# A change to a kernel

A Trainium2 kernel in Tile. Each change is traced through the code before it is run; then its result is given, and at the end why.

## The inputs

From the reference program:

~~~python
kernel_name = 'mk_prb_d2_jaxref_r4_c920f0'
~~~

The reference program's inputs, by name, type and shape:

~~~text
L0_attn_x: float32 [8, 512, 256]
L0_attn_W_in: float32 [1024, 256]
L0_attn_conv_w: float32 [512, 1, 4]
L0_attn_conv_b: float32 [512]
L0_attn_W_xproj: float32 [48, 512]
L0_attn_W_dt: float32 [512, 16]
L0_attn_b_dt: float32 [512]
L0_attn_A_log: float32 [512, 16]
L0_attn_D_param: float32 [512]
L0_attn_W_out: float32 [256, 512]
L0_ffn_w_gate: float32 [704, 256]
L0_ffn_w_up: float32 [704, 256]
L0_ffn_w_down: float32 [256, 704]
L1_attn_w_qkv: float32 [768, 256]
L1_attn_b_qkv: float32 [768]
L1_attn_w_out: float32 [256, 256]
L1_attn_b_out: float32 [256]
L1_ffn_wqkv: float32 [2, 256, 1536]
L1_ffn_q_scale: float32 [2, 64]
L1_ffn_k_scale: float32 [2, 64]
L1_ffn_wo: float32 [2, 512, 256]
L1_ffn_ln_g: float32 [2, 256]
L1_ffn_ln_b: float32 [2, 256]
L1_ffn_w1: float32 [2, 256, 1364]
L1_ffn_b1: float32 [2, 1364]
L1_ffn_w2: float32 [2, 682, 256]
L1_ffn_b2: float32 [2, 256]
~~~

## The kernel

This version passes the check below. Parts that the changes do not touch are left out, as marked.

~~~python
from contextlib import ExitStack
import concourse.bass as bass
import concourse.tile as tile
from concourse import mybir
from concourse.masks import make_identity
from concourse._compat import with_exitstack
FP = mybir.dt.float32
BF = mybir.dt.bfloat16
AF = mybir.ActivationFunctionType
ALU = mybir.AluOpType
AX = mybir.AxisListType
PSUM = bass.MemoryType.PSUM
DRAM = bass.MemoryType.DRAM
P = 128
NB, L, D = 8, 512, 256
NT = L // P
KC = D // P
DI, NS, DR = 512, 16, 16
NC = DI // P
FI = 704
FB = 88
QB = 16
NI = (FI + P - 1) // P
NH, HD, HP = 16, 16, 32
LH, LD = 8, 64
IN = LH * LD
DEPTH = 2
HID = 682
NHC = (HID + P - 1) // P
EPS = 1e-5
MASKED = -1e30
@with_exitstack
def tile_kernel(ctx: ExitStack, tc: tile.TileContext, a: dict, out: bass.AP):
    nc = tc.nc
    pe, dve, act, pool, sp = nc.tensor, nc.vector, nc.scalar, nc.gpsimd, nc.sync
    flip = [0]
    def evac(dst, src):
        flip[0] ^= 1
        if flip[0]:
            dve.tensor_copy(dst, src)
        else:
            act.copy(dst, src)
    def rsqrt(dst, var, eps):
        act.activation(dst, var, AF.Sqrt, bias=eps)
        dve.reciprocal(dst, dst)
    def layernorm(x, xn, sm):
        st = sm.tile([P, NT, 6], FP, tag="ln_st", name="ln_st")
        mv = sm.tile([P, NT, 2], FP, tag="ln_mv", name="ln_mv")
        rs = sm.tile([P, NT], FP, tag="ln_rs", name="ln_rs")
        for t in range(NT):
            dve.bn_stats(st[:, t, :], x[:, t, :])
            dve.bn_aggr(mv[:, t, :], st[:, t, :])
        rsqrt(rs, mv[:, :, 1], eps_t)
        for t in range(NT):
            dve.tensor_scalar(
                xn[:, t, :], x[:, t, :], mv[:, t, 0:1], rs[:, t : t + 1], ALU.subtract, ALU.mult
            )
    def to_channels(x, dst, ptr, tag="tr"):
        for k in range(KC):
            ps = ptr.tile([P, L], FP, tag=tag, name="ps_tr")
            for t in range(NT):
                pe.transpose(ps[:, t * P : (t + 1) * P], x[:, t, k * P : (k + 1) * P], ident)
            evac(dst[:, k, :], ps)
    def fp4(src, dst, p, f, q, sm):
        n = f // QB
        amax = sm.tile([P, FI // QB], FP, tag="q_amax", name="q_amax")[:p, :n]
        sc = sm.tile([P, FI // QB], FP, tag="q_sc", name="q_sc")[:p, :n]
        r = sm.tile([P, FI // QB], FP, tag="q_r", name="q_r")[:p, :n]
        v = q.tile([P, FI], FP, tag="q_v", name="q_v")[:p, :f]
        m = q.tile([P, FI], BF, tag="q_m", name="q_m")[:p, :f]
        def blocks(x):
            return x.rearrange("p (n b) -> p n b", b=QB)
        def spread(x):
            return x.unsqueeze(2).to_broadcast([p, n, QB])
        dve.tensor_reduce(amax, blocks(src), AX.X, ALU.max, apply_absolute_value=True)
# ... lines 76 to 84 left out
    const = ctx.enter_context(tc.tile_pool(name="const", bufs=1))
    dram = ctx.enter_context(tc.tile_pool(name="dram", bufs=2, space=DRAM))
    ident = const.tile([P, P], FP, name="ident")
    make_identity(nc, ident)
    eps_t = const.tile([P, 1], FP, name="eps_t")
    pool.memset(eps_t, EPS)
    def load(p, src, shape, name, eng=sp):
        t = p.tile(shape, FP, name=name)
        eng.dma_start(t, src)
        return t
    def chunks(w):
        return w.rearrange("(k p) n -> p k n", p=P)
    x1_d = [dram.tile([P, NT, D], FP, tag=f"x1_{b}", bufs=1, name=f"x1_{b}") for b in range(NB)]
    with ExitStack() as s0:
        w0 = s0.enter_context(tc.tile_pool(name="w0", bufs=1))
        w1 = s0.enter_context(tc.tile_pool(name="io0", bufs=2))
        sm = s0.enter_context(tc.tile_pool(name="sm0", bufs=3))
        one = s0.enter_context(tc.tile_pool(name="one0", bufs=1))
        rot = s0.enter_context(tc.tile_pool(name="rot0", bufs=3))
        q = s0.enter_context(tc.tile_pool(name="q0", bufs=2))
        pmm = s0.enter_context(tc.tile_pool(name="pmm0", bufs=4, space=PSUM))
        pda = s0.enter_context(tc.tile_pool(name="pda0", bufs=2, space=PSUM))
        py = s0.enter_context(tc.tile_pool(name="py0", bufs=1, space=PSUM))
        def load_x(b):
            t = w1.tile([P, NT, D], FP, tag="x", name=f"x_{b}")
            sp.dma_start(t, a["x"][b].rearrange("(t p) d -> p t d", p=P))
            return t
# ... lines 112 to 123 left out
        w_g = w0.tile([P, KC, FI], FP, name="w_g")
        w_u = w0.tile([P, KC, FI], FP, name="w_u")
        w_d = w0.tile([P, NI, D], FP, name="w_d")
        for name, dst in (("w_gate", w_g), ("w_up", w_u)):
            src = a[name].rearrange("(j p) d -> p j d", p=FB)
            for j in range(0, FI // FB, 2):
                raw = q.tile([P, FI], FP, tag="q_src", name="q_src")[:FB, : 2 * D]
                act.dma_start(raw.rearrange("p (j d) -> p j d", j=2), src[:, j : j + 2, :])
                fp4(raw, raw, FB, 2 * D, q, sm)
                ps = pmm.tile([P, L], FP, tag="mm", name="ps_w")
# ... lines 134 to 144 left out
        def inner_to_partitions(src, dst):
            for c0, c1 in ((0, 4), (4, NI)):
                ps = pmm.tile([P, L], FP, tag="mm", name="ps_i")
                for c in range(c0, c1):
                    n = min(P, FI - c * P)
                    pe.transpose(ps[:n, (c - c0) * P : (c - c0 + 1) * P], src[:, c * P : c * P + n], ident)
                full = c1 - c0 - (c1 * P > FI)
                evac(dst[:, c0 : c0 + full, :], ps[:, : full * P].rearrange("p (c n) -> p c n", n=P))
                if c0 + full < c1:
                    n = FI - (c1 - 1) * P
                    evac(dst[:n, c1 - 1, :], ps[:n, full * P : (full + 1) * P])
        for r in range(D // P):
            raw = q.tile([P, FI], FP, tag="q_src", name="q_src")
# ... lines 158 to 160 left out
        for b in range(NB):
            x = x_next
            xn = one.tile([P, NT, D], FP, tag="xn", name="xn")
            layernorm(x, xn, sm)
            xt = one.tile([P, KC, L], FP, tag="xt", name="xt")
# ... lines 166 to 168 left out
            u = w1.tile([P, NC, L], FP, tag="u", name="u")
            for c in range(NC):
                ps = pmm.tile([P, L], FP, tag="mm", name="ps_in")
# ... lines 172 to 175 left out
                cv = rot.tile([P, L], FP, tag="t0", name="cv")
# ... lines 177 to 184 left out
            ps = pmm.tile([P, L], FP, tag="mm", name="ps_xp")
# ... lines 186 to 189 left out
            xd = w1.tile([DR + 2 * NS, L], FP, tag="xd", name="xd")
            act.copy(xd, ps[: DR + 2 * NS, :])
            bc_d = dram.tile([2 * NS, L], FP, tag="bc_d", name="bc_d")
            sp.dma_start(bc_d, xd[DR:, :])
            delta = one.tile([P, NC, L], FP, tag="delta", name="delta")
            du = one.tile([P, NC, L], FP, tag="du", name="du")
            for c in range(NC):
                ps = pmm.tile([P, L], FP, tag="mm", name="ps_dt")
                pe.matmul(ps, w_dt[:, c * P : (c + 1) * P], xd[:DR, :], start=True, stop=True)
                e = rot.tile([P, L], FP, tag="t0", name="e")
                w = rot.tile([P, L], FP, tag="t1", name="w")
                act.activation(e, ps, AF.Abs, bias=b_dt[:, c : c + 1])
                act.activation(delta[:, c, :], ps, AF.Relu, bias=b_dt[:, c : c + 1])
                act.activation(e, e, AF.Exp, scale=-1.0)
                dve.tensor_scalar(w, e, 1.0, None, ALU.add)
                dve.scalar_tensor_tensor(e, w, 1.0, e, ALU.subtract, ALU.subtract)
                act.activation(w, w, AF.Ln)
                pool.tensor_tensor(w, w, e, ALU.subtract)
                pool.tensor_tensor(delta[:, c, :], delta[:, c, :], w, ALU.add)
                pool.tensor_tensor(du[:, c, :], delta[:, c, :], u[:, c, :], ALU.mult)
            xs = w1.tile([P, NT, D], FP, tag="xs", name="xs")
            xq = one.tile([P, NT, D], FP, tag="xq", name="xq")
            for t in range(0, NT, 2):
                fp4(
                    xn[:, t : t + 2, :].rearrange("p t d -> p (t d)"),
                    xq[:, t : t + 2, :].rearrange("p t d -> p (t d)"),
                    P, 2 * D, q, sm,
                )
            xqt = one.tile([P, KC, L], FP, tag="xqt", name="xqt")
            to_channels(xq, xqt, pmm, "mm")
            for t in range(NT):
                h = q.tile([P, FI], FP, tag="q_src", name="h")
                n = FI // 2
                for half in range(2):
                    cols = slice(half * n, (half + 1) * n)
                    pg = pmm.tile([P, L], FP, tag="mm", name="ps_g")
# ... lines 226 to 230 left out
                    pu = pmm.tile([P, L], FP, tag="mm", name="ps_u")
                    for k in range(KC):
# ... lines 233 to 235 left out
                        )
                    act.activation(h[:, cols], pg[:, :n], AF.Silu)
                    dve.tensor_tensor(h[:, cols], h[:, cols], pu[:, :n], ALU.mult)
                fp4(h, h, P, FI, q, sm)
                ht = q.tile([P, NI, P], FP, tag="ht", name="ht")
                inner_to_partitions(h, ht)
                ps = pmm.tile([P, L], FP, tag="mm", name="ps_d")
# ... lines 243 to 248 left out
            for c0 in range(0, NC, 2):
                ys = [py.tile([P, L], FP, tag=f"y{i}", name=f"y{i}") for i in range(2)]
                for n in range(NS):
                    bc = rot.tile([P, 2, L], FP, tag="bc", name="bc")
# ... lines 253 to 256 left out
                    for i in range(2):
                        c = c0 + i
                        da = pda.tile([P, L], FP, tag="da", name="da")
                        act.activation(da, delta[:, c, :], AF.Exp, scale=a_neg[:, c, n : n + 1])
                        hh = rot.tile([P, L], FP, tag="h", bufs=4, name="hh")
                        dve.tensor_tensor(hh, du[:, c, :], bc[:, 0, :], ALU.mult)
# ... lines 263 to 265 left out
                for i in range(2):
                    c = c0 + i
                    ps = pmm.tile([P, L], FP, tag="mm", name="ps_z")
                    for k in range(KC):
# ... lines 270 to 273 left out
                    z = rot.tile([P, L], FP, tag="t1", name="z")
                    act.activation(z, ps, AF.Silu)
                    dve.scalar_tensor_tensor(
                        u[:, c, :], u[:, c, :], d_par[:, c : c + 1], ys[i], ALU.mult, ALU.add
                    )
                    pool.tensor_tensor(u[:, c, :], u[:, c, :], z, ALU.mult)
            for t in range(NT):
                ps = pmm.tile([P, L], FP, tag="mm", name="ps_o")
# ... lines 282 to 286 left out
                dve.tensor_tensor(xs[:, t, :], xs[:, t, :], ps[:, :D], ALU.add)
            act.dma_start(x1_d[b], xs)
    with ExitStack() as s1:
        w0 = s1.enter_context(tc.tile_pool(name="w1", bufs=1))
        w1 = s1.enter_context(tc.tile_pool(name="io1", bufs=2))
        sm = s1.enter_context(tc.tile_pool(name="sm1", bufs=3))
        one = s1.enter_context(tc.tile_pool(name="one1", bufs=1))
        rot = s1.enter_context(tc.tile_pool(name="rot1", bufs=2))
        pmm = s1.enter_context(tc.tile_pool(name="pmm1", bufs=6, space=PSUM))
        po = s1.enter_context(tc.tile_pool(name="po1", bufs=2, space=PSUM))
        def load_x1(b):
            t = w1.tile([P, NT, D], FP, tag="x1", name=f"x1s_{b}")
            sp.dma_start(t, x1_d[b])
            return t
        x1_next = load_x1(0)
        def weights(tag, shape, src):
            t = one.tile(shape, FP, tag=tag, name=tag)
            sp.dma_start(t, src)
            return t
        wq = load(w0, chunks(a["wq"]), [P, KC, NH * HP], "wq")
        wk = load(w0, chunks(a["wk"]), [P, KC, NH * HP], "wk")
        wv = load(w0, chunks(a["wv"]), [P, KC, NH * HP], "wv")
        bq = load(w0, a["bq"], [P, 4], "bq")
        bk = load(w0, a["bk"], [P, 4], "bk")
        bv = load(w0, a["bv"].unsqueeze(0).to_broadcast([P, NH * HP]), [P, NH * HP], "bv")
        wao = load(w0, chunks(a["wao"]), [P, KC, D], "wao")
        bsum = load(w0, a["bao"].unsqueeze(0).to_broadcast([P, D]), [P, D], "bsum")
        b2l = rot.tile([P, L], FP, tag="rv", bufs=1, name="b2l")[:, :D]
        sp.dma_start(b2l, a["b2"][DEPTH - 1].unsqueeze(0).to_broadcast([P, D]))
        pool.tensor_tensor(bsum, bsum, b2l, ALU.add)
        nms = [w0.tile([P, 4, P], FP, name=f"nm{i}") for i in range(2)]
        for nm in nms:
            pool.memset(nm, 0.0)
        identb = w0.tile([P, P], BF, name="identb")
        dve.tensor_copy(identb, ident)
        ones = w0.tile([P, P], FP, name="ones")
        pool.memset(ones, 1.0 / D)
        raw = rot.tile([P, L], FP, tag="rv", bufs=1, name="raw_mask")[:, : 2 * P]
        raw = raw.rearrange("p (m n) -> p m n", n=P)
        sp.dma_start(raw, a["mask"].rearrange("m p n -> p m n"))
        msk = [w0.tile([P, 4, P], BF, name=f"mask{w}") for w in range(2)]
# ... lines 328 to 331 left out
        for l in range(DEPTH):
            tab = weights("tab", [P, 4, NT, LD], a["rotary"])
            for i, name in ((0, "q_scale"), (2, "k_scale")):
                qs = sm.tile([P, LD], FP, tag="qs", bufs=2, name="qs")
                sp.dma_start(qs, a[name][l].unsqueeze(0).to_broadcast([P, LD]))
                if i == 0:
                    dve.tensor_scalar(qs, qs, 8.0, None, ALU.mult)
                hd = LD // 2
                for t in range(NT):
# ... lines 341 to 343 left out
            tab_d.append(dram.tile([P, 4, NT, LD], FP, tag=f"tab_{l}", bufs=1, name=f"tab_{l}"))
            sp.dma_start(tab_d[l], tab)
            lng.append(load(w0, a["lng"][l], [P, KC], f"lng{l}"))
            lnb.append(load(w0, a["lnb"][l], [P, KC], f"lnb{l}"))
            b1.append(load(w0, a["b1"][l], [P, 2, NHC], f"b1{l}"))
            b2c.append(load(w0, a["b2c"][l], [P, KC], f"b2c{l}"))
        S0 = 8
        def stream(name):
            s = w1.tile([P, KC, L + S0], FP, tag="s", bufs=4, name=name)
            pool.memset(s[:, 1, S0 - 1 : S0], 0.0)
            return s
        def shifted(s, k, t0=0, n=L):
            at = S0 + t0 - (k == 1)
            return s[:, k, at : at + n]
        def softmax_t(ps, g, nk):
            nm = sm.tile([P, 4], FP, tag="nm", name="nm")
            rs = sm.tile([P, 4], FP, tag="rs", name="rs")
            dve.tensor_reduce(nm[:, :g], ps.rearrange("p (g n) -> p g n", g=g), AX.X, ALU.max, negate=True)
            pr = rot.tile([P, L], FP, tag="prt", bufs=6, name="pr")
            for i in range(g):
                act.activation(
                    pr[:, i * nk : (i + 1) * nk], ps[:, i * nk : (i + 1) * nk], AF.Exp,
                    bias=nm[:, i : i + 1], accum_out=rs[:, i : i + 1],
                )
            dve.reciprocal(rs[:, :g], rs[:, :g])
            for i in range(g):
                dve.tensor_scalar(
                    pr[:, i * nk : (i + 1) * nk], pr[:, i * nk : (i + 1) * nk], rs[:, i : i + 1], None, ALU.mult
                )
            pt = pmm.tile([P, L], FP, tag="mm", name="pt")
            for j in range(4):
                pe.transpose(pt[:, j * P : (j + 1) * P], pr[:, j * P : (j + 1) * P], ident)
            prt = rot.tile([P, L], FP, tag="prt", bufs=6, name="prt")
            evac(prt, pt)
            return prt
        def av(jobs, keys, v, width, o):
            nkt = len(keys)
            for i in range(len(jobs[0][1])):
                for j in range(nkt):
                    for prt, heads in jobs:
                        h = heads[i]
                        r, c = h * width % P, h * width // P
                        pe.matmul(
                            o[r : r + width, c * P : (c + 1) * P],
                            v[:, keys[j], h * width : (h + 1) * width],
                            prt[:, (i * nkt + j) * P : (i * nkt + j + 1) * P],
                            start=(j == 0), stop=(j == nkt - 1),
                        )
        for b in range(NB):
            x1 = x1_next
            xn = one.tile([P, NT, D], FP, tag="xn", name="xn")
            layernorm(x1, xn, sm)
            s = stream("s0")
            to_channels(xn, s[:, :, S0:], pmm, "mm")
            if b + 1 < NB:
                x1_next = load_x1(b + 1)
            qt = one.tile([P, 4, L], FP, tag="bqt", name="qt")
            kt = one.tile([P, 4, L], FP, tag="bkt", name="kt")
            v = one.tile([P, NT, IN], FP, tag="bv", name="v")
            for dst, wt, bias, sc in ((qt, wq, bq, 0.25), (kt, wk, bk, 1.0)):
                for c in range(4):
                    ps = pmm.tile([P, L], FP, tag="mm", name="ps_qk")
                    for k in range(KC):
                        pe.matmul(
                            ps, wt[:, k, c * P : (c + 1) * P], s[:, k, S0:],
                            start=(k == 0), stop=(k == KC - 1),
                        )
                    dve.tensor_scalar(dst[:, c, :], ps, bias[:, c : c + 1], sc, ALU.add, ALU.mult)
            for t in range(NT):
                ps = pmm.tile([P, L], FP, tag="mm", name="ps_v")
                for k in range(KC):
                    pe.matmul(
                        ps, s[:, k, S0 + t * P : S0 + (t + 1) * P], wv[:, k, :],
                        start=(k == 0), stop=(k == KC - 1),
                    )
                dve.tensor_tensor(v[:, t, :], ps, bv, ALU.add)
            def rows(g, n=HP):
                return slice(g * HP, g * HP + n)
            def both(x, j):
                return x.rearrange("p (j n) -> p j n", n=P)[:, 0 : j + 1 : j, :]
            def halves(x, i):
                return x[:, 2 * i * P : 2 * (i + 1) * P].rearrange("p (j n) -> p j n", n=P)
            for w in (1, 2, 3, 0):
                nm = nms[w % 2]
                for c0 in range(0, 4, 1 if w == 0 else 2):
                    banks = [pmm.tile([P, L], FP, tag="mm", name="ps_s") for g in range(4)]
                    for i in range(1 if w == 0 else 2):
                        c = c0 + i
                        for g in range(4):
                            q_ = qt[rows(g, HD), c, w * P : (w + 1) * P]
                            k_ = kt[rows(g, HD), c, :]
                            if w == 0:
                                pe.matmul(banks[g], q_, k_, start=True, stop=True)
                            else:
                                pe.matmul(halves(banks[g], i), q_, both(k_, w), start=True, stop=True)
                    for g in range(4):
                        at = g * HP + HD
                        if w == 0:
                            dve.tensor_reduce(nm[:, c0, at : at + 1], banks[g], AX.X, ALU.max, negate=True)
                        else:
                            dve.tensor_reduce(
                                nm[:, c0 : c0 + 2, at], banks[g].rearrange("p (i n) -> p i n", i=2),
                                AX.X, ALU.max, negate=True,
                            )
                pt = pmm.tile([P, L], FP, tag="mm", name="pt_nm")
                for c in range(4):
                    pe.transpose(pt[:, c * P : (c + 1) * P], nm[:, c, :], ident)
                qw = qt[:, :, w * P : (w + 1) * P]
                dve.tensor_tensor(qw, qw, pt.rearrange("p (c n) -> p c n", n=P), ALU.add)
            ot = one.tile([P, 4, L], FP, tag="bot", name="ot")
            for c0 in (0, 2):
                o = [po.tile([P, L], FP, tag="o", name="o") for i in range(2)]
                for j in range(NT):
                    for c in ((c0, c0 + 1) if j == 0 else (c0,)):
                        banks = [pmm.tile([P, L], FP, tag="mm", name="ps_st") for g in range(4)]
                        heads = [c] if j == 0 else [c, c + 1]
                        for i, c1 in enumerate(heads):
                            for g in range(4):
                                k_ = kt[rows(g), c1, j * P : (j + 1) * P]
                                q_ = qt[rows(g), c1, :]
                                if j == 0:
                                    pe.matmul(banks[g], k_, q_, start=True, stop=True)
                                else:
                                    pe.matmul(halves(banks[g], i), k_, both(q_, j), start=True, stop=True)
                        pts = []
                        for g in range(4):
                            pt = rot.tile([P, L], FP, tag="prt", bufs=6, name="pt_e")
                            act.activation(pt, banks[g], AF.Exp)
                            pts.append(pt)
                        for i, c1 in enumerate(heads):
                            for g in range(4):
                                h = 4 * c1 + g
                                v_ = v[:, j, h * HP : (h + 1) * HP]
                                dst = o[c1 - c0][rows(g), :]
                                if j == 0:
                                    pe.matmul(dst, v_, pts[g], start=True, stop=False)
                                else:
                                    pe.matmul(
                                        both(dst, j), v_, halves(pts[g], i), start=False, stop=(j == NT - 1)
                                    )
                for i in range(2):
                    evac(ot[:, c0 + i, :], o[i])
            for t in range(NT):
                ps = pmm.tile([P, L], FP, tag="mm", name="pt_o")
                for c in range(4):
                    pe.transpose(ps[:, c * P : (c + 1) * P], ot[:, c, t * P : (t + 1) * P], ident)
                ph = ps.rearrange("p (h d) -> p h d", d=HP)
                rs = sm.tile([P, NH], FP, tag="rs", name="rs")
                dve.reciprocal(rs, ph[:, :, HD])
                on = rot.tile([P, D], FP, tag="on", name="on")
# ... lines 494 to 497 left out
                ps = pmm.tile([P, L], FP, tag="mm", name="pt_on")
                for k in range(KC):
                    pe.transpose(ps[:, k * P : (k + 1) * P], on[:, k * P : (k + 1) * P], ident)
                ont = rot.tile([P, KC, P], FP, tag="ot", name="ont")
                evac(ont, ps[:, : KC * P].rearrange("p (k n) -> p k n", n=P))
                ps = pmm.tile([P, L], FP, tag="mm", name="ps_ao")
                for k in range(KC):
                    pe.matmul(ps[:, :D], ont[:, k, :], wao[:, k, :], start=(k == 0), stop=(k == KC - 1))
                dve.tensor_tensor(x1[:, t, :], x1[:, t, :], ps[:, :D], ALU.add)
                pool.tensor_tensor(x1[:, t, :], x1[:, t, :], bsum, ALU.add)
            for l in range(DEPTH):
                wqkv = weights("wqkv", [P, KC, 3 * IN], chunks(a["wqkv"][l]))
                tab = weights("tab", [P, 4, NT, LD], tab_d[l])
                wo = weights("wo", [P, IN // P, D], chunks(a["wo"][l]))
                wf1 = weights("wf1", [P, KC, 2 * HID], chunks(a["wf1"][l]))
                wf2 = weights("wf2", [P, NHC, D], chunks(a["wf2"][l]))
                qt = one.tile([P, IN // P, L], FP, tag="qt", name="lqt")
                kt = one.tile([P, IN // P, L], FP, tag="kt", name="lkt")
                v = one.tile([P, NT, IN], FP, tag="v", name="lv")
                hd = LD // 2
                for t in range(NT):
                    sq = rot.tile([P, 2, LH, LD], FP, tag="sq", bufs=1, name="sq")
                    r1 = rot.tile([P, 2, LH, LD], FP, tag="r1", name="r1")
                    r2 = rot.tile([P, 2, LH, LD], FP, tag="r2", bufs=1, name="r2")
                    for i in range(3):
                        ps = pmm.tile([P, L], FP, tag="mm", name="ps_qkv")
# ... lines 524 to 528 left out
                        if i == 2:
                            act.copy(v[:, t, :], ps)
                            continue
                        ph = ps.rearrange("p (h d) -> p h d", d=LD)
                        def row(at, cols):
                            x = tab[:, 2 * i + at, t, cols]
                            return x.unsqueeze(1).to_broadcast([P, LH, x.shape[1]])
                        act.activation(sq[:, i], ph, AF.Square)
                        dve.tensor_tensor(r1[:, i], ph, row(0, slice(0, LD)), ALU.mult)
                        dve.tensor_tensor(r2[:, i, :, :hd], ph[:, :, hd:], row(1, slice(0, hd)), ALU.mult)
                        dve.tensor_tensor(r2[:, i, :, hd:], ph[:, :, :hd], row(1, slice(hd, LD)), ALU.mult)
                    ss = sm.tile([P, 2 * LH], FP, tag="ss", name="ss")
                    dve.tensor_reduce(ss, sq.rearrange("p i h d -> p (i h) d"), AX.X, ALU.add)
                    act.activation(ss, ss, AF.Sqrt)
                    dve.tensor_scalar(ss, ss, 1e-12, None, ALU.max)
                    dve.reciprocal(ss, ss)
                    pool.tensor_tensor(r1, r1, r2, ALU.add)
                    r1h = r1.rearrange("p i h d -> p (i h) d")
                    pool.tensor_tensor(r1h, r1h, ss.unsqueeze(2).to_broadcast([P, 2 * LH, LD]), ALU.mult)
                    for i, dst in enumerate((qt, kt)):
                        pt = pmm.tile([P, L], FP, tag="mm", name="pt_qk")
                        rf = r1[:, i].rearrange("p h d -> p (h d)")
                        for c in range(IN // P):
                            pe.transpose(pt[:, c * P : (c + 1) * P], rf[:, c * P : (c + 1) * P], ident)
                        evac(
                            dst[:, :, t * P : (t + 1) * P], pt.rearrange("p (c n) -> p c n", n=P)
                        )
                ot = one.tile([P, IN // P, L], FP, tag="lot", name="lot")
                for w in range(NT):
                    keys = [w] if w == 0 else [w - 1, w]
                    nk = len(keys) * P
                    g = L // nk
                    o = po.tile([P, L], FP, tag="o", name="lo")
                    for p in range(LH // g // 2):
                        banks = []
                        for r in range(2):
                            ps = pmm.tile([P, L], FP, tag="mm", name="ps_ls")
                            pe.matmul(ps, identb, msk[min(w, 1)], start=True, stop=False)
                            banks.append((ps, [2 * (g * p + i) + r for i in range(g)]))
                        for i in range(g):
                            for r, (ps, heads) in enumerate(banks):
                                h = heads[i]
                                pe.matmul(
                                    ps[:, i * nk : (i + 1) * nk],
                                    qt[LD * r : LD * (r + 1), h // 2, w * P : (w + 1) * P],
                                    kt[LD * r : LD * (r + 1), h // 2, keys[0] * P : keys[0] * P + nk],
                                    start=False, stop=(i == g - 1),
                                )
                        av([(softmax_t(ps, g, nk), heads) for ps, heads in banks], keys, v, LD, o)
                    evac(ot[:, :, w * P : (w + 1) * P], o.rearrange("p (c n) -> p c n", n=P))
                sa = stream("sa")
                for m in range(KC):
                    ps = pmm.tile([P, L], FP, tag="mm", name="ps_wo")
                    for c in range(IN // P):
                        pe.matmul(
                            ps, wo[:, c, m * P : (m + 1) * P], ot[:, c, :],
                            start=(c == 0), stop=(c == IN // P - 1),
                        )
                    dve.tensor_tensor(sa[:, m, S0:], s[:, m, S0:], ps, ALU.add)
                hn = one.tile([P, KC, L], FP, tag="hn", name="hn")
                pm = pmm.tile([P, L], FP, tag="mm", name="ps_mu")
                for k in range(KC):
                    pe.matmul(pm, ones, shifted(sa, k), start=(k == 0), stop=(k == KC - 1))
                for k in range(KC):
                    dve.tensor_tensor(hn[:, k, :], shifted(sa, k), pm, ALU.subtract)
                pv = pmm.tile([P, L], FP, tag="mm", name="ps_var")
                for k in range(KC):
                    sq2 = rot.tile([P, L], FP, tag="prt", bufs=6, name="sq2")
                    act.activation(sq2, hn[:, k, :], AF.Square)
                    pe.matmul(pv, ones, sq2, start=(k == 0), stop=(k == KC - 1))
                rv = rot.tile([P, L], FP, tag="rv", bufs=1, name="rv")
                act.activation(rv, pv, AF.Ln, bias=eps_t)
                act.activation(rv, rv, AF.Exp, scale=-0.5)
                for k in range(KC):
                    pool.tensor_tensor(hn[:, k, :], hn[:, k, :], rv, ALU.mult)
                    dve.tensor_scalar(
                        hn[:, k, :], hn[:, k, :], lng[l][:, k : k + 1], lnb[l][:, k : k + 1], ALU.mult, ALU.add
                    )
                ht = one.tile([P, NHC, L], FP, tag="ht", name="ht")
                for c in range(NHC):
                    m = min(P, HID - c * P)
                    pa = pmm.tile([P, L], FP, tag="mm", name="ps_a")
                    pg = pmm.tile([P, L], FP, tag="mm", name="ps_g")
                    for dst, off in ((pg, HID), (pa, 0)):
                        for k in range(KC):
                            pe.matmul(
                                dst[:m], wf1[:, k, off + c * P : off + c * P + m], hn[:, k, :],
                                start=(k == 0), stop=(k == KC - 1),
                            )
                    gl = rot.tile([P, L], FP, tag="prt", bufs=6, name="gl")
                    act.activation(gl[:m], pg[:m], AF.Gelu, bias=b1[l][:m, 1, c : c + 1])
                    dve.scalar_tensor_tensor(
                        ht[:m, c, :], pa[:m], b1[l][:m, 0, c : c + 1], gl[:m], ALU.add, ALU.mult
                    )
                if l + 1 < DEPTH:
                    s = stream("sf")
                    for m in range(KC):
                        ps = pmm.tile([P, L], FP, tag="mm", name="ps_w2")
# ... lines 627 to 632 left out
                        dve.scalar_tensor_tensor(
                            s[:, m, S0:], ps, b2c[l][:, m : m + 1], sa[:, m, S0:], ALU.add, ALU.add
                        )
                    continue
                for t in range(NT):
                    cols = slice(t * P, (t + 1) * P)
                    ps = pmm.tile([P, L], FP, tag="mm", name="ps_y")
                    for c in range(NHC):
                        n = min(P, HID - c * P)
                        pe.matmul(ps[:, :D], ht[:n, c, cols], wf2[:n, c, :], start=(c == 0), stop=False)
                    for k in range(KC):
                        pe.matmul(
                            ps[:, k * P : (k + 1) * P], sa[:, k, S0 + t * P : S0 + (t + 1) * P], ident,
                            start=False, stop=(k == KC - 1),
                        )
                    dve.tensor_tensor(x1[:, t, :], x1[:, t, :], ps[:, :D], ALU.add)
                sp.dma_start(out[b].rearrange("(t p) d -> p t d", p=P), x1)
def kernel(**inputs):
    import numpy as np
    import concourse.bacc as bacc
    from concourse.bass_utils import run_bass_kernel_spmd
    f = np.float32
    i = {k: np.asarray(v) for k, v in inputs.items()}
    def cols(x):
        return np.swapaxes(x.reshape(*x.shape[:-1], -1, P), -1, -2)
    def headed(x, pad=0.0):
        y = np.zeros((*x.shape[:-1], NH, HP), f)
        y[..., HD] = pad
        y[..., :HD] = x.reshape(*x.shape[:-1], NH, HD)
        return y.reshape(*x.shape[:-1], NH * HP)
    def padded(x, axis, n):
        pad = [(0, 0)] * x.ndim
        pad[axis] = (0, n - x.shape[axis])
        return np.pad(x, pad)
# ... lines 667 to 669 left out
    freqs = np.tile(tok[:, None] * inv_freq[None, :], 2)
    base = (half + f(0.4 * LD)) / f(1.4 * LD)
    scale = np.tile(base[None, :] ** ((tok - L // 2) / f(P // 2))[:, None], 2)
# ... lines 673 to 675 left out
    rotary = rotary.reshape(4, NT, P, LD).transpose(2, 0, 1, 3)
    r, c = np.arange(P)[:, None], np.arange(P)[None, :]
    mask = np.stack([np.where(c >= r, 0.0, MASKED), np.where(c <= r, 0.0, MASKED)]).astype(f)
    wqkv, bqkv = i["L1_attn_w_qkv"], i["L1_attn_b_qkv"]
# ... lines 680 to 715 left out
    }
    nc = bacc.Bacc("TRN2", target_bir_lowering=False, num_devices=1)
    arrays = {f"in_{k}": np.ascontiguousarray(v) for k, v in arrays.items()}
    aps = {
        k[3:]: nc.dram_tensor(k, v.shape, mybir.dt.from_np(v.dtype), kind="ExternalInput").ap()
        for k, v in arrays.items()
    }
    out = nc.dram_tensor("out_0", (NB, L, D), FP, kind="ExternalOutput").ap()
# ... lines 724 to 728 left out
~~~

## The check

Each version is built for the chip and then run in the instruction-level simulator with its race detector on. The run must end, and the outputs must be finite and agree with the reference within bounds. A version can fail by a data race, a semaphore race, a deadlock, NaN or inf, wrong values, a read of memory that it has not written, or a refusal by the build. The simulator fills memory that was never written with NaN and refuses most reads of bytes that still belong to an earlier tile. Tile gives a tile its slot at its first write; tiles of one tag take their slots in the order in which the code first writes them, while other ready work may be reordered; a deadlock over slots is found when the kernel is built.

## Change 1, to the kernel above

~~~diff
--- before.py
+++ after.py
@@ -293,12 +293,11 @@
         one = s1.enter_context(tc.tile_pool(name="one1", bufs=1))
         rot = s1.enter_context(tc.tile_pool(name="rot1", bufs=2))
         pmm = s1.enter_context(tc.tile_pool(name="pmm1", bufs=6, space=PSUM))
-        po = s1.enter_context(tc.tile_pool(name="po1", bufs=2, space=PSUM))
+        po = s1.enter_context(tc.tile_pool(name="po1", bufs=1, space=PSUM))
         def load_x1(b):
             t = w1.tile([P, NT, D], FP, tag="x1", name=f"x1s_{b}")
             sp.dma_start(t, x1_d[b])
             return t
-        x1_next = load_x1(0)
         def weights(tag, shape, src):
             t = one.tile(shape, FP, tag=tag, name=tag)
             sp.dma_start(t, src)
@@ -348,8 +347,8 @@
             b1.append(load(w0, a["b1"][l], [P, 2, NHC], f"b1{l}"))
             b2c.append(load(w0, a["b2c"][l], [P, KC], f"b2c{l}"))
         S0 = 8
-        def stream(name):
-            s = w1.tile([P, KC, L + S0], FP, tag="s", bufs=4, name=name)
+        def stream(name, tag="s"):
+            s = w1.tile([P, KC, L + S0], FP, tag=tag, name=name)
             pool.memset(s[:, 1, S0 - 1 : S0], 0.0)
             return s
         def shifted(s, k, t0=0, n=L):
@@ -359,7 +358,7 @@
             nm = sm.tile([P, 4], FP, tag="nm", name="nm")
             rs = sm.tile([P, 4], FP, tag="rs", name="rs")
             dve.tensor_reduce(nm[:, :g], ps.rearrange("p (g n) -> p g n", g=g), AX.X, ALU.max, negate=True)
-            pr = rot.tile([P, L], FP, tag="prt", bufs=6, name="pr")
+            pr = rot.tile([P, L], FP, tag="prt", bufs=5, name="pr")
             for i in range(g):
                 act.activation(
                     pr[:, i * nk : (i + 1) * nk], ps[:, i * nk : (i + 1) * nk], AF.Exp,
@@ -373,7 +372,7 @@
             pt = pmm.tile([P, L], FP, tag="mm", name="pt")
             for j in range(4):
                 pe.transpose(pt[:, j * P : (j + 1) * P], pr[:, j * P : (j + 1) * P], ident)
-            prt = rot.tile([P, L], FP, tag="prt", bufs=6, name="prt")
+            prt = rot.tile([P, L], FP, tag="prt", bufs=5, name="prt")
             evac(prt, pt)
             return prt
         def av(jobs, keys, v, width, o):
@@ -389,14 +388,13 @@
                             prt[:, (i * nkt + j) * P : (i * nkt + j + 1) * P],
                             start=(j == 0), stop=(j == nkt - 1),
                         )
-        for b in range(NB):
-            x1 = x1_next
-            xn = one.tile([P, NT, D], FP, tag="xn", name="xn")
+        def sparse(b):
+            x1 = load_x1(b)
+            xn = one.tile([P, NT, D], FP, tag="hn", name="xn")
             layernorm(x1, xn, sm)
-            s = stream("s0")
+            s = stream("s0", "s0")
             to_channels(xn, s[:, :, S0:], pmm, "mm")
-            if b + 1 < NB:
-                x1_next = load_x1(b + 1)
+            yield
             qt = one.tile([P, 4, L], FP, tag="bqt", name="qt")
             kt = one.tile([P, 4, L], FP, tag="bkt", name="kt")
             v = one.tile([P, NT, IN], FP, tag="bv", name="v")
@@ -409,6 +407,7 @@
                             start=(k == 0), stop=(k == KC - 1),
                         )
                     dve.tensor_scalar(dst[:, c, :], ps, bias[:, c : c + 1], sc, ALU.add, ALU.mult)
+                    yield
             for t in range(NT):
                 ps = pmm.tile([P, L], FP, tag="mm", name="ps_v")
                 for k in range(KC):
@@ -417,6 +416,7 @@
                         start=(k == 0), stop=(k == KC - 1),
                     )
                 dve.tensor_tensor(v[:, t, :], ps, bv, ALU.add)
+                yield
             def rows(g, n=HP):
                 return slice(g * HP, g * HP + n)
             def both(x, j):
@@ -445,44 +445,43 @@
                                 nm[:, c0 : c0 + 2, at], banks[g].rearrange("p (i n) -> p i n", i=2),
                                 AX.X, ALU.max, negate=True,
                             )
+                    yield
                 pt = pmm.tile([P, L], FP, tag="mm", name="pt_nm")
                 for c in range(4):
                     pe.transpose(pt[:, c * P : (c + 1) * P], nm[:, c, :], ident)
                 qw = qt[:, :, w * P : (w + 1) * P]
                 dve.tensor_tensor(qw, qw, pt.rearrange("p (c n) -> p c n", n=P), ALU.add)
+                yield
             ot = one.tile([P, 4, L], FP, tag="bot", name="ot")
-            for c0 in (0, 2):
-                o = [po.tile([P, L], FP, tag="o", name="o") for i in range(2)]
-                for j in range(NT):
-                    for c in ((c0, c0 + 1) if j == 0 else (c0,)):
-                        banks = [pmm.tile([P, L], FP, tag="mm", name="ps_st") for g in range(4)]
-                        heads = [c] if j == 0 else [c, c + 1]
-                        for i, c1 in enumerate(heads):
-                            for g in range(4):
-                                k_ = kt[rows(g), c1, j * P : (j + 1) * P]
-                                q_ = qt[rows(g), c1, :]
-                                if j == 0:
-                                    pe.matmul(banks[g], k_, q_, start=True, stop=True)
-                                else:
-                                    pe.matmul(halves(banks[g], i), k_, both(q_, j), start=True, stop=True)
-                        pts = []
+            for c in range(4):
+                o = po.tile([P, L], FP, tag="bo", name="o")
+                for js in ((0,), (1, 2), (3,)):
+                    banks = [pmm.tile([P, L], FP, tag="mm", name="ps_st") for g in range(4)]
+                    n = L if js == (0,) else 2 * P * len(js)
+                    for i, j in enumerate(js):
                         for g in range(4):
-                            pt = rot.tile([P, L], FP, tag="prt", bufs=6, name="pt_e")
-                            act.activation(pt, banks[g], AF.Exp)
-                            pts.append(pt)
-                        for i, c1 in enumerate(heads):
-                            for g in range(4):
-                                h = 4 * c1 + g
-                                v_ = v[:, j, h * HP : (h + 1) * HP]
-                                dst = o[c1 - c0][rows(g), :]
-                                if j == 0:
-                                    pe.matmul(dst, v_, pts[g], start=True, stop=False)
-                                else:
-                                    pe.matmul(
-                                        both(dst, j), v_, halves(pts[g], i), start=False, stop=(j == NT - 1)
-                                    )
-                for i in range(2):
-                    evac(ot[:, c0 + i, :], o[i])
+                            k_ = kt[rows(g), c, j * P : (j + 1) * P]
+                            q_ = qt[rows(g), c, :]
+                            if j == 0:
+                                pe.matmul(banks[g], k_, q_, start=True, stop=True)
+                            else:
+                                pe.matmul(halves(banks[g], i), k_, both(q_, j), start=True, stop=True)
+                    pts = []
+                    for g in range(4):
+                        pt = rot.tile([P, L], FP, tag="pte", bufs=4, name="pt_e")
+                        act.activation(pt[:, :n], banks[g][:, :n], AF.Exp)
+                        pts.append(pt)
+                    for i, j in enumerate(js):
+                        for g in range(4):
+                            h = 4 * c + g
+                            v_ = v[:, j, h * HP : (h + 1) * HP]
+                            dst = o[rows(g), :]
+                            if j == 0:
+                                pe.matmul(dst, v_, pts[g], start=True, stop=False)
+                            else:
+                                pe.matmul(both(dst, j), v_, halves(pts[g], i), start=False, stop=(j == NT - 1))
+                    yield
+                evac(ot[:, c, :], o)
             for t in range(NT):
                 ps = pmm.tile([P, L], FP, tag="mm", name="pt_o")
                 for c in range(4):
@@ -505,6 +504,10 @@
                     pe.matmul(ps[:, :D], ont[:, k, :], wao[:, k, :], start=(k == 0), stop=(k == KC - 1))
                 dve.tensor_tensor(x1[:, t, :], x1[:, t, :], ps[:, :D], ALU.add)
                 pool.tensor_tensor(x1[:, t, :], x1[:, t, :], bsum, ALU.add)
+                yield
+            done[b] = (x1, s)
+        def local(b):
+            x1, s = done.pop(b)
             for l in range(DEPTH):
                 wqkv = weights("wqkv", [P, KC, 3 * IN], chunks(a["wqkv"][l]))
                 tab = weights("tab", [P, 4, NT, LD], tab_d[l])
@@ -545,6 +548,7 @@
                     pool.tensor_tensor(r1, r1, r2, ALU.add)
                     r1h = r1.rearrange("p i h d -> p (i h) d")
                     pool.tensor_tensor(r1h, r1h, ss.unsqueeze(2).to_broadcast([P, 2 * LH, LD]), ALU.mult)
+                    yield
                     for i, dst in enumerate((qt, kt)):
                         pt = pmm.tile([P, L], FP, tag="mm", name="pt_qk")
                         rf = r1[:, i].rearrange("p h d -> p (h d)")
@@ -553,12 +557,13 @@
                         evac(
                             dst[:, :, t * P : (t + 1) * P], pt.rearrange("p (c n) -> p c n", n=P)
                         )
+                    yield
                 ot = one.tile([P, IN // P, L], FP, tag="lot", name="lot")
                 for w in range(NT):
                     keys = [w] if w == 0 else [w - 1, w]
                     nk = len(keys) * P
                     g = L // nk
-                    o = po.tile([P, L], FP, tag="o", name="lo")
+                    o = po.tile([P, L], FP, tag="lo", name="lo")
                     for p in range(LH // g // 2):
                         banks = []
                         for r in range(2):
@@ -575,6 +580,7 @@
                                     start=False, stop=(i == g - 1),
                                 )
                         av([(softmax_t(ps, g, nk), heads) for ps, heads in banks], keys, v, LD, o)
+                        yield
                     evac(ot[:, :, w * P : (w + 1) * P], o.rearrange("p (c n) -> p c n", n=P))
                 sa = stream("sa")
                 for m in range(KC):
@@ -585,6 +591,7 @@
                             start=(c == 0), stop=(c == IN // P - 1),
                         )
                     dve.tensor_tensor(sa[:, m, S0:], s[:, m, S0:], ps, ALU.add)
+                yield
                 hn = one.tile([P, KC, L], FP, tag="hn", name="hn")
                 pm = pmm.tile([P, L], FP, tag="mm", name="ps_mu")
                 for k in range(KC):
@@ -593,7 +600,7 @@
                     dve.tensor_tensor(hn[:, k, :], shifted(sa, k), pm, ALU.subtract)
                 pv = pmm.tile([P, L], FP, tag="mm", name="ps_var")
                 for k in range(KC):
-                    sq2 = rot.tile([P, L], FP, tag="prt", bufs=6, name="sq2")
+                    sq2 = rot.tile([P, L], FP, tag="prt", bufs=5, name="sq2")
                     act.activation(sq2, hn[:, k, :], AF.Square)
                     pe.matmul(pv, ones, sq2, start=(k == 0), stop=(k == KC - 1))
                 rv = rot.tile([P, L], FP, tag="rv", bufs=1, name="rv")
@@ -604,6 +611,7 @@
                     dve.tensor_scalar(
                         hn[:, k, :], hn[:, k, :], lng[l][:, k : k + 1], lnb[l][:, k : k + 1], ALU.mult, ALU.add
                     )
+                yield
                 ht = one.tile([P, NHC, L], FP, tag="ht", name="ht")
                 for c in range(NHC):
                     m = min(P, HID - c * P)
@@ -615,11 +623,12 @@
                                 dst[:m], wf1[:, k, off + c * P : off + c * P + m], hn[:, k, :],
                                 start=(k == 0), stop=(k == KC - 1),
                             )
-                    gl = rot.tile([P, L], FP, tag="prt", bufs=6, name="gl")
+                    gl = rot.tile([P, L], FP, tag="prt", bufs=5, name="gl")
                     act.activation(gl[:m], pg[:m], AF.Gelu, bias=b1[l][:m, 1, c : c + 1])
                     dve.scalar_tensor_tensor(
                         ht[:m, c, :], pa[:m], b1[l][:m, 0, c : c + 1], gl[:m], ALU.add, ALU.mult
                     )
+                    yield
                 if l + 1 < DEPTH:
                     s = stream("sf")
                     for m in range(KC):
@@ -633,6 +642,7 @@
                         dve.scalar_tensor_tensor(
                             s[:, m, S0:], ps, b2c[l][:, m : m + 1], sa[:, m, S0:], ALU.add, ALU.add
                         )
+                    yield
                     continue
                 for t in range(NT):
                     cols = slice(t * P, (t + 1) * P)
@@ -646,7 +656,22 @@
                             start=False, stop=(k == KC - 1),
                         )
                     dve.tensor_tensor(x1[:, t, :], x1[:, t, :], ps[:, :D], ALU.add)
+                    yield
                 sp.dma_start(out[b].rearrange("(t p) d -> p t d", p=P), x1)
+        def beside(main, other, steps, others):
+            at = 0
+            for i, _ in enumerate(main):
+                while other is not None and at * steps < (i + 1) * others:
+                    at += 1
+                    if next(other, main) is main:
+                        other = None
+            for _ in other or ():
+                pass
+        done = {}
+        for _ in sparse(0):
+            pass
+        for b in range(NB):
+            beside(local(b), sparse(b + 1) if b + 1 < NB else None, 51, 43)
 def kernel(**inputs):
     import numpy as np
     import concourse.bacc as bacc
~~~

### Trace

1. Hunks in order.
- `po` goes to `bufs=1`; the prefetch `x1_next = load_x1(0)` is removed.
- `stream` takes a tag and uses the pool's `bufs=2` instead of 4.
- `pr` and `prt` (tag `prt`): 6 to 5 slots.
- The batch loop head becomes generator `sparse(b)`: own `load_x1(b)`, `xn` on tag `hn`, `s` on tag `s0`.
- Yields after the q, k, v and max steps.
- Sparse attention is rewritten: one `o` (tag `bo`) per `c`, key groups (0,), (1,2), (3,), new tag `pte` with 4 slots, Exp over `[:n]`.
- `done[b] = (x1, s)`; the rest becomes `local(b)`, with yields; its `o` takes tag `lo`.
- `sq2`, `gl`: `prt` at 5 slots.
- `beside` interleaves `local(b)` with `sparse(b+1)`, constants 51 and 43.

2. Driver. Is `done[b+1]` set before it is popped? Yields in `local` per layer: 8 + (1+2+2+2) + 1 + 1 + 6 = 23, plus 1 for l=0 and 4 for l=1, total 51. In `sparse`: 1 + 8 + 4 + (3×3 + 5) + 12 + 4 = 43. At i=0, `0 < 43` pulls one step and `51 < 43` stops. At i=25, `at` is 22. At i=50, `at` is 43, the last yield. `local` then issues the `out[b]` DMA, and `for _ in other or (): pass` runs `done[b] = (x1, s)`. For b=7 `other` is None. The pop always finds its entry.

3. PSUM space. `mm` 6 + `bo` 1 + `lo` 1, each `[P, L]` fp32 = one 2 KiB bank. That makes 8, the count the Trainium skill's page "PSUM — Partial Sum Buffer" gives per partition.

4. SBUF space, bytes per partition, small tiles rounded to 32.
- const: 512 + 32 = 544.
- `w0`: 12288 + 64 + 2048 + 2048 + 1024 + 4096 + 256 + 512 + 2048 + 320 = 24704.
- `w1`: `x1` 8192, `s0` 2×4160, `s` 2×4160 = 24832, unchanged.
- `one`: 32768 + 4096 + 12288 + 4096 + 10912 + 6144 + 32768 + 4096 + 12288 = 119456 (tag `xn` gone, −4096).
- `rot`: 2048 + 10240 + 8192 + 2048 + 2048 + 4096 + 8192 + 4096 = 40960 (+6144).
- `sm`: 288 + 96 + 96 + 512 + 96 + 192 + 192 = 1472.
Total 211968, against 209920 before. The Trainium skill's page "SBUF — State Buffer" puts the usable size at about 208 KiB, 212992 bytes. It fits by 1024 bytes on the printed tiles. Lines 328–331, 341–343, 494–497, 524–528 and 627–632 are left out, and the limit is approximate.

5. Tag `hn`, one slot, two users. Can `xn` wait on a slot whose reader comes later? Write order: xn(0), xn(1) after step 0 of `local(0)`, hn(0,l0), hn(0,l1), xn(2). `xn` is written by `layernorm` and last read by `to_channels(xn, s[:, :, S0:], pmm, "mm")`, before the first yield. hn(b,l1) is last read by the `wf1` matmuls, traced before `local(b+1)` begins. Each tile's readers precede the next tile's first write, and both shapes are 4096 bytes.

6. Tags `x1`, `s0`, `s`, two slots each. x1(b) lives until the `out[b]` DMA; x1(b+2) is first written during `local(b+1)`, after it. s0(b) is last read in layer 0 of `local(b)`, beside s0(b+1). Tag `s` runs sa0, sf, sa1, sa0'. The memset of sa1 takes the slot of sa0, last read in `s[:, m, S0:], ps, b2c..., sa[:, m, S0:]`, earlier in the code. sa0' takes the slot of sf, last read in `tensor_tensor(sa[:, m, S0:], s[:, m, S0:], ps, ...)`. Two live at most. The removed prefetch carried no hand-written wait; `layernorm` reads `x1` under its name after the DMA.

7. Tag `mm` across yields. Does one generator hold a bank while the other needs it? Every yield follows the reader: `tensor_scalar(dst..., ps...)`, the `tensor_reduce` of `banks[g]`, the Exp, `evac`, the Gelu pair. A step needs at most 4 banks at once, in either generator (two `ps_ls` plus `pt`s in `local`). Six slots cover that with none carried over.

8. Other shared or shrunk tags. `rs` in `sm` serves both generators. In `softmax_t` it is read before the return; in `sparse` its use falls in the left-out lines 494–497, ahead of that trip's yield. `prt`: pr0, prt0, pr1, prt1 is four tiles before `av`, under 5. `pte`: four written, four read by the value matmuls before the yield; the next four wait only on those. `r1` crosses a yield, but only `local` uses that tag. `nms` belongs to `sparse` alone.

9. Rewritten attention, c=0.
- js=(0,): n=512; `matmul(banks[g], k_, q_)` fills 512 columns, all read by Exp.
- js=(1,2): n=512; i=0 writes columns 0:256 from query blocks {0,1}, i=1 writes 256:512 from {0,2}. The second `start=True` clears bits, not data, and each is a single matmul, so nothing is lost.
- js=(3,): n=256; only 0:256 is written. Is the unwritten half read? `act.activation(pt[:, :n], banks[g][:, :n], AF.Exp)` stops at 256, and `halves(pts[g], 0)` reads 0:256.
Pairs: key block 0 meets all queries, key block j meets query blocks 0 and j, the same set as before. For c=3, h = 12..15 reaches `v` columns 384:512.

10. Accumulation in `bo` across yields. j=0 issues `start=True` on `o[rows(g), :]`, one 32-partition quadrant each, all 512 columns. The Trainium skill's page "PSUM — Partial Sum Buffer" states that such a start clears bits only in its own bank and written quadrants, and that matmuls complete in program order. So g=1 leaves g=0 intact, and j=1,2,3 add onto set bits. Interleaved matmuls of `local` land in `mm` or `lo` banks, separate live tiles. The warning on row tiles is met: `banks[g]` receives only `rows(g)` operands, and the writes into `o` contract over all 128 rows. `evac(ot[:, c, :], o)` reads a fully written bank and precedes the next `bo` write. `lo` likewise is evacuated before the next w.

11. Operands and names. New instructions are ScalarE Exp from PSUM to SBUF and PE matmuls with SBUF inputs, both legal. `rows`, `both`, `halves` sit inside `sparse` and the printed lines of `local` do not call them; `local` defines its own `hd`, `qt`, `kt`, `v`, `ot`.

12. Weighing. No slot cycle, unwritten read or index error turned up. The nearest threat is SBUF space, 1024 bytes under an approximate limit, which would show as a build refusal. The riskiest new access is the half-written bank at js=(3,), closed by `banks[g][:, :n]` with n=256. The forecast is that this version builds and passes.

Verdict before the run: it passes the check (chance of passing: 80 in 100).

### Result

The version passed the check. It also gave the right result on a Trainium2 chip.

## Why change 1 passed

A near version was refused by the build:

~~~text
ValueError: Not enough space for pool "rot1" with 40 kb per partition, max_allocated=0 in MemoryType.SB. There was 36.84375 kb per partition left
  Pool allocated at kernel.py:294
  line 750, in kernel: tile_kernel(tc, aps, out)
~~~

From that version to this one:

~~~diff
--- before.py
+++ after.py
@@ -391,5 +391,5 @@
         def sparse(b):
             x1 = load_x1(b)
-            xn = one.tile([P, NT, D], FP, tag="xn", name="xn")
+            xn = one.tile([P, NT, D], FP, tag="hn", name="xn")
             layernorm(x1, xn, sm)
             s = stream("s0", "s0")
~~~

The tightest place is SBUF space. The change adds tag `pte` (4 × 2048 = 8192 bytes per partition) and drops one `prt` slot (2048), so `rot1` grows by 6144 to 40960 bytes, the "40 kb per partition" of the message. The line that pays for it is `xn = one.tile([P, NT, D], FP, tag="hn", name="xn")`: by the code, tiles of one tag share slots, and both `xn` and `hn` are 4096 bytes, so `one1`, opened before `rot1`, shrinks by 4096.

The near version kept `tag="xn"`. The build refused it: "There was 36.84375 kb per partition left", that is 37728 bytes, 3232 short of 40960. With the shared tag, 37728 + 4096 = 41824 bytes are left, 864 to spare. The deciding rule comes from the message: a pool must fit in what earlier pools leave.

Sharing one slot cannot close a cycle, because `to_channels(xn, s[:, :, S0:], pmm, "mm")`, the last reader of `xn`, stands before the first `yield` of `sparse`, and each `hn` is last read by the `wf1` matmuls before the next `xn` is written. The half-filled bank at `js == (3,)` is covered by `banks[g][:, :n]` with n = 256. The chip run gave the right result as well.

The trace in hindsight. Step 4 decided it, with steps 5 and 9: it credited "tag `xn` gone, −4096" and got `rot` = 40960, as the message prints. Its margin is off: "It fits by 1024 bytes", repeated in step 12, where the message gives 37728 + 4096 − 40960 = 864. It rested on an approximate limit of 208 KiB and on left-out lines; its figures leave 37888 bytes before `rot1` in the near version, the message 37728. Step 8 rested on left-out lines for the reader of `rs` in `sparse`. The result settles the space doubt and the slot order on `hn`, `s` and `mm`.

To carry over. When a change adds a tag or slots to an SBUF pool in a kernel near the limit, add up bytes per partition pool by pool, and check which retagged tile pays for the growth. For a tile moved onto another tile's single slot, check that its last reader comes before the other's first write in code order.
